# A change to a kernel

A Trainium2 kernel in raw Bass. Each change is traced through the code before it is run; then its result is given, and at the end why.

## The inputs

From the reference program:

~~~python
kernel_name = 'mk_xattn_ffn_d1_seqx_r8_17efa5'
~~~

The reference program's inputs, by name, type and shape:

~~~text
x: float32 [32, 64, 512]
ctx_4096: float32 [32, 64, 512]
L0_xattn_Wq: float32 [64, 64]
L0_xattn_bq: float32 [64]
L0_xattn_Wk: float32 [64, 64]
L0_xattn_bk: float32 [64]
L0_xattn_Wv: float32 [64, 64]
L0_xattn_bv: float32 [64]
L0_xattn_Wo: float32 [64, 64]
L0_xattn_bo: float32 [64]
L0_ffn_qweight: int32 [64, 512]
L0_ffn_qzeros: int32 [4, 64]
L0_ffn_scales: float16 [4, 512]
L0_ffn_g_idx: int32 [512]
L0_ffn_bias: float16 [512]
~~~

## The kernel

This version passes the check below. Parts that the changes do not touch are left out, as marked.

~~~python
from contextlib import ExitStack
import concourse.bass as bass
from concourse import mybir
F32 = mybir.dt.float32
BF16 = mybir.dt.bfloat16
F16 = mybir.dt.float16
I32 = mybir.dt.int32
ALU = mybir.AluOpType
ACT = mybir.ActivationFunctionType
AX = mybir.AxisListType
P = 128
B, C, T = 32, 64, 512
H, WIN = 8, 16
HD = C // H
HH = H // 2
PAIRS = 2
NB = 2 * PAIRS
STEPS = B // NB
QB = 16
KB = 32
NU = T // QB
LEFT = WIN // 2
TP = (NU - 1) * QB + KB
OCT = 8
NQ = NU // 4
NO = NU // OCT
CELLS = OCT * NB
SLOTS = 8
GROUPS, IN_F, OUT_F = 4, 512, 512
NIB = 8
KC = IN_F // P
EPS = 1e-5
MASKED = 1e30
SUM_LAG, NORM_LAG = 2, 3
TURN_LAG, REST_LAG, VALUE_LAG, TAKE_LAG = 4, 5, 6, 7
S_BANKS = 2
FILLED = (2, 6)
ENDING = 5
WARM = 2
LAST_ON_BANK = {0: 6, 1: 7}
LAST_PARTS = (slice(0, 6 * 64), slice(6 * 64, T))
class Step:
    def __init__(self, i, k):
        self.i, self.k = i, k
        self.par = k % 2
    def after(self, per, event=0):
        return self.i * (2 * per) + (self.k * per + event + 1)
    def before(self, per):
        return self.i * (2 * per) + self.k * per
    def shift(self, d):
        return Step(self.i, self.k + d)
def run_steps(eng, step, ending):
    step(Step(0, 0), False, False, True, True)
    step(Step(0, 1), False, True, True, True)
    for k in range(2, STEPS - 1):
        step(Step(0, k), True, True, True, True)
    step(Step(0, STEPS - 1), True, True, True, False, range(ENDING))
    ending(Step(0, STEPS - 1), Step(0, STEPS - 2))
def lagged(s, lag, cur, done, at):
    if s >= lag:
        return [(at, s - lag)] if cur else []
    return [(at.shift(-1), s - lag + SLOTS)] if done else []
def lagged_octet(s, lag, cur, done, at):
    return [(st, k // 2) for st, k in lagged(s, lag, cur, done, at) if k % 2 == 0]
def build(nc, x, ctx_in, wq, bq, wk, bk, wv, bv, wo, bo, qweight, qzeros, scales, g_idx, bias, out):
# ... lines 66 to 68 left out
    with ExitStack() as es:
        def sb(name, shape, dt=F32):
            return es.enter_context(nc.sbuf_tensor(name, shape, dt))
        def ps(name):
            return es.enter_context(nc.psum_tensor(name, [P, 512], F32))
        def sem(name):
            return es.enter_context(nc.semaphore(name))
# ... lines 76 to 79 left out
        rstd, shift, rstd2, shift2 = (sb(name, [P, PAIRS]) for name in ("rstd", "shift", "rstd2", "shift2"))
# ... lines 81 to 89 left out
        v_diag = sb("v_diag", [P, 2, NU, H, NB, HD], F16)
# ... lines 91 to 118 left out
        batch_of_row = sb("batch_of_row", [P, NB])
# ... lines 120 to 126 left out
        def carve(n, dt):
            taken[0] += 2 * n
            return scratch[:, taken[0] - 2 * n:taken[0]].bitcast(dt)
        part_i, part_f = carve(4, I32), carve(4, F32)
        col_i, col_f = carve(P, I32), carve(P, F32)
        ahead, before, beyond = carve(KB, F32), carve(KB, F32), carve(KB, F32)
# ... lines 133 to 136 left out
        s_pair = es.enter_context(nc.psum_tensor("ps_s", [P, 2, 512], F32))
        t_pair = es.enter_context(nc.psum_tensor("ps_t", [P, 2, 512], F32))
        ps_s = [s_pair[:, i, :] for i in range(S_BANKS)]
        ps_t = [t_pair[:, i, :] for i in range(2)]
        ps_o = es.enter_context(nc.psum_tensor("ps_o", [P, 2, 512], F32))
# ... lines 142 to 181 left out
        k_rest = sem("k_rest")
        q_zeroed = [sem(f"q_zeroed{i}") for i in range(2)]
        q_spread = [sem(f"q_spread{i}") for i in range(2)]
        k_zeroed = sem("k_zeroed")
        k_spread = sem("k_spread")
        vt_ready = sem("vt_ready")
        v_rest = sem("v_rest")
        v_diag_ready = sem("v_diag_ready")
        v_diag_first = sem("v_diag_first")
        scored = sem("scored")
        maxed = sem("maxed")
        shifted = sem("shifted")
        exped = sem("exped")
        halved = sem("halved")
        summed = sem("summed")
        inverted = sem("inverted")
        normed = sem("normed")
        turned = sem("turned")
        windowed = sem("windowed")
        p_main = sem("p_main")
        p_rest = sem("p_rest")
        valued = sem("valued")
        att_ready = sem("att_ready")
        wo_done = sem("wo_done")
# ... lines 206 to 219 left out
        N_FFN_LOADS = 3
        N_BIAS_LOADS = 4
        N_LATE_LOADS = 2
        SPREAD = 16 * H
        K_SPREAD = 16 * 2 * PAIRS
        def x_row(at, view):
            if isinstance(at.i, int):
                return view[2 * at.i + at.k]
            return view[bass.ds(at.i * 2 + at.k, 1), :, :, :].rearrange("n p q t -> (n p) q t")
        def bank_of_probs(k):
            return probs[:, k // 2, 4 * (k % 2):4 * (k % 2) + 4, :, :].rearrange("p u b w -> p (u b w)")
        def q_bank(at, pr):
            return ps_o[:, 0, :] if at.k == 0 and pr == 1 else ps_m[0][:, :]
        def k_bank(at, pr):
            return ps_o[:, 1, :] if at.k == 0 and pr == 1 else ps_m[1][:, :]
        def bias_halves(eng, tile, vector):
            for b in range(2):
                eng.dma_start(tile[b * C:(b + 1) * C, :], vector.rearrange("(h c) -> c h", c=HD).unsqueeze(2),
                              allow_slow_non_contiguous=True).then_inc(biases_in, 16)
# ... lines 239 to 248 left out
        def zeros_of_q(half):
            return q_diag[:, 2 * half:2 * half + 2, :, :, :].rearrange("p f u h t -> p (f u h t)").bitcast(F32)
        def zeros_of_k(par):
            return k_diag[par][:, :, :, :, :].rearrange("p q b a t -> p (q b a t)").bitcast(F32)
        def is_last(at):
            return at.k == STEPS - 1
        def turn_bank(at, q):
            return (ps_s if is_last(at) and q >= 6 else ps_t)[q % 2]
        def value_banks(at, o):
            return t_pair if is_last(at) and o == NO - 1 else ps_o
        def pt_of(at, q):
            if is_last(at) and q >= 6:
                return xn[:, q % 2, :].bitcast(F16).rearrange("p (a u c) -> p a u c", a=2, c=P)
            return pt[:, q % 2, :, :, :]
        def out_bank(at, pr):
            return (ps_s if is_last(at) else ps_m)[pr]
        def part_bank(pr, part):
            return (ps_s[pr], ps_o[:, pr, :])[part]
        def x1_of(at, pr):
            return (x_sb if is_last(at) else x1s[at.par])[:, pr, :]
        def x2_of(at, pr):
            return v_parts[1 - at.par][:, pr, 0:2 * T].bitcast(F32) if is_last(at) else x2[:, pr, :]
        def x2t_of(at, pr):
            return c_sb[:, pr, :].bitcast(F16) if is_last(at) else x2t[:, pr, :]
        def ff_of(at, pr):
            return k32[:, pr * T // 2:(pr + 1) * T // 2].bitcast(F16) if is_last(at) else ff16[:, pr, :]
        def of_head(at, o, h):
            rows = slice(h * NB * HD, (h + 1) * NB * HD)
            return (att[at.par][rows, 2 * o:2 * o + 2, :, :].rearrange("p q f (u t) -> p (q f u) t", t=QB),
                    value_banks(at, o)[rows, :, :].rearrange("p q (a h t) -> p (q a) h t", h=HH, t=QB)[:, :, h, :])
        block = es.enter_context(nc.Block())
        @block.sync
        def _(sp):
            def load_x(at):
                if at.k > 0:
                    sp.wait_ge(xn_ready, at.before(2))
                sp.dma_start(x_sb[:, :, :], x_row(at, x_v)).then_inc(x_in, 16)
            def load_c(at):
                if at.k > 0:
                    sp.wait_ge(k_done, at.before(2))
                    sp.wait_ge(v_done, at.before(2))
                sp.dma_start(c_sb[:, :, :], x_row(at, ctx_v)).then_inc(c_in, 16)
            def load_residual(at):
                if at.k > 0:
                    sp.wait_ge(x1_ready, at.before(2))
                sp.dma_start(xr_sb[:, :, :], x_row(at, x_v)).then_inc(xr_in, 16)
            def store(at, pr):
                sp.wait_ge(out_ready, at.after(2, pr))
                sp.dma_start(x_row(at, out_v)[:, pr, :], x1_of(at, pr)).then_inc(stored[pr], 16)
            def spread_q(at, half):
                sp.wait_ge(q_rest, at.after(2, 1))
                if at.k == 0:
                    sp.wait_ge(q_zeroed[half], 1)
                else:
                    sp.wait_ge(scored, at.shift(-1).after(8, 4 * half + 3))
                quarters_of_q(range(2 * half, 2 * half + 2), q_spread[half])
            def quarters_of_q(some, signal):
                rows = slice(some[0], some[-1] + 1)
                for h in range(H):
                    sp.dma_start(q_diag[h:P:H, rows, :, h, :].rearrange("p f u t -> p (f u) t"),
                                 q_parts[h:P:H, rows, :, :, :].rearrange("p f q a (u t) -> p (f q a u) t", t=QB)
                                 ).then_inc(signal, 16)
            def step(at, done2, done, cur, nxt):
                more = at.k + 2 < STEPS
                for s in range(SLOTS):
# ... lines 314 to 328 left out
            def twice(w):
                return w.unsqueeze(0).broadcast_to([2, C, w.shape[1]])
# ... lines 331 to 364 left out
        def _(pool):
# ... lines 366 to 372 left out
            def root(at, mv, var_done, rs, sh, rs_done):
                pool.wait_ge(var_done, at.after(4, 3))
                pool.tensor_tensor(rs[:, :], mv[:, :, 1], minus_half[:, :], ALU.pow).then_inc(rs_done, 1)
                pool.wait_ge(rs_done, at.after(2, 0))
                pool.tensor_tensor(sh[:, :], mv[:, :, 0], rs[:, :], ALU.mult).then_inc(rs_done, 1)
            def rest_of_q(at, pr):
                pool.wait_ge(q_out, at.after(2, pr))
                pool.tensor_tensor(q_parts[:, :, pr, 1, :], q32[:, :].rearrange("p (f t) -> p f t", f=4),
                                   q_parts[:, :, pr, 0, :], ALU.subtract).then_inc(q_rest, 1)
            def rest_of_k(at, pr):
                pool.wait_ge(k_out, at.after(2, pr))
                pool.tensor_tensor(k_parts[:, 1, pr, :], k32[:, :], k_parts[:, 0, pr, :],
                                   ALU.subtract).then_inc(k_rest, 1)
            def outputs(at, pr):
                if at.k == 0 and pr == 0:
                    pool.wait_ge(late_in, 16 * N_LATE_LOADS)
                pool.wait_ge(ff_out, at.after(2, pr))
                pool.tensor_tensor(ff_of(at, pr), ff_of(at, pr), bias_sb[:, :], ALU.add).then_inc(ff_biased, 1)
                pool.wait_ge(ff_biased, at.after(2, pr))
                pool.tensor_tensor(x1_of(at, pr), x1_of(at, pr), ff_of(at, pr), ALU.add).then_inc(out_ready, 1)
            def half_sums(at, o):
                pool.wait_ge(exped, at.after(8, 2 * o + 1))
                if at.k > 0 or o > 0:
                    pool.wait_ge(summed, at.before(NO) + o)
                src = probs[:, o, :, :, :].rearrange("p u b w -> p (u b) w")
                pool.tensor_tensor(half_sum[:, :, :], src[:, :, 0:KB // 2], src[:, :, KB // 2:KB],
                                   ALU.add).then_inc(halved, 1)
            def normalise(at, o):
                pool.wait_ge(inverted, at.after(NO, o))
                src = probs[:, o, :, :, :].rearrange("p u b w -> p (u b) w")
                pool.tensor_tensor(src, src, inv_sum[:, o % 2, :].unsqueeze(2).broadcast_to([P, CELLS, KB]),
                                   ALU.mult).then_inc(normed, 1)
            def step(at, done2, done, cur, nxt, slots=range(SLOTS)):
                for s in slots:
                    if cur and not done and s == 2:
                        root(at.shift(1), mean_var, x_var, rstd, shift, x_rstd)
                    for st, o in lagged_octet(s, SUM_LAG, cur, done, at):
                        half_sums(st, o)
                    if cur and s == 6 and at.k + 2 < STEPS:
                        root(at.shift(2), mean_var, x_var, rstd, shift, x_rstd)
                    for st, o in lagged_octet(s, NORM_LAG, cur, done, at):
                        normalise(st, o)
                    if done2 and nxt and s == 2:
                        outputs(at.shift(-2), 0)
                    if done2 and nxt and s == 6:
                        outputs(at.shift(-2), 1)
                    if done and s == 7:
                        root(at.shift(-1), mean_var2, x1_var, rstd2, shift2, x1_rstd)
                    if nxt and s in (3, 4):
                        rest_of_q(at.shift(1), s - 3)
                    if nxt and s in (4, 5):
                        rest_of_k(at.shift(1), s - 4)
            def root_of_last(pr):
                pool.wait_ge(last_var, 3 * (pr + 1))
                one = slice(pr, pr + 1)
                pool.tensor_tensor(rstd2[:, one], mean_var2[:, pr, 1:2], minus_half[:, one], ALU.pow).then_inc(last_rstd, 1)
                pool.wait_ge(last_rstd, 2 * pr + 1)
                pool.tensor_tensor(shift2[:, one], mean_var2[:, pr, 0:1], rstd2[:, one], ALU.mult).then_inc(last_rstd, 1)
            def ending(last, prev):
                normalise(last, 1)
                half_sums(last, 2)
                normalise(last, 2)
                half_sums(last, 3)
                normalise(last, 3)
                root(prev, mean_var2, x1_var, rstd2, shift2, x1_rstd)
                pool.wait_ge(x2_ready, prev.after(2, 1))
                root_of_last(0)
                root_of_last(1)
# ... lines 441 to 446 left out
        def _(act):
            def normed_rows(pr, src, dst, rs, sh, ready):
                act.activation(dst, src, ACT.Identity, scale=rs[:, pr:pr + 1],
                               bias=sh[:, pr:pr + 1]).then_inc(ready, 1)
            def norm_x(at):
                act.wait_ge(x_rstd, at.after(2, 1))
                act.wait_ge(q_done, at.before(2))
                for pr in range(PAIRS):
                    normed_rows(pr, x_sb[:, pr, :], xn[:, pr, :], rstd, shift, xn_ready)
            def norm_x1(at, pr):
                if is_last(at):
                    act.wait_ge(last_rstd, 2 * (pr + 1))
                    act.wait_ge(v_diag_ready, at.shift(-1).after(2, 1))
                else:
                    act.wait_ge(x1_rstd, at.after(2, 1))
                    if at.k > 0:
                        act.wait_ge(ft_done, at.shift(-1).after(2, pr))
                normed_rows(pr, x1_of(at, pr), x2_of(at, pr), rstd2, shift2, x2_ready)
            def lay_out(tile, n, rows, b):
                return act.activation(tile[rows, b * C:(b + 1) * C], w_rows[rows, n, :], ACT.Copy)
            act.wait_ge(half_ready, 1)
            act.activation(gate[:, :], minus_half[:, 0:1], ACT.Copy).then_inc(warmed, 1)
            bias_halves(act, bq_sb, bq)
            bias_halves(act, bk_sb, bk)
# ... lines 471 to 476 left out
            def weight_turned(n, tile):
                act.wait_ge(w_turned, n + 1)
                src, dst = (ps_s + ps_t)[n][:, 0:P], tile[:, :]
                if n < 2:
                    src = src.rearrange("p (b h c) -> p b h c", b=2, c=HD)
                    dst = dst.rearrange("p (b c h) -> p b h c", b=2, c=HD)
                act.activation(dst, src, ACT.Copy).then_inc(wt_copied, 1)
            weight_turned(0, wq_t)
            weight_turned(1, wk_t)
# ... lines 486 to 490 left out
            op.then_inc(laid, 1)
            def q_taken_out(at, pr):
                act.wait_ge(q_done, at.after(2, pr))
                if at.k == 0:
                    act.activation(q_parts[:, :, pr, 0, :], q_bank(at, pr).rearrange("p (f t) -> p f t", f=4),
                                   ACT.Identity, bias=bq_sb[:, 0:1]).then_inc(q_out, 1)
                    return
                act.wait_ge(q_rest, at.before(2) + pr)
                if at.k > 0 and pr == 0:
                    for half in range(2):
                        act.wait_ge(q_spread[half], at.before(SPREAD))
                act.activation(q32[:, :], ps_m[0][:, :], ACT.Identity, bias=bq_sb[:, 0:1])
                act.activation(q_parts[:, :, pr, 0, :], ps_m[0][:, :].rearrange("p (f t) -> p f t", f=4), ACT.Identity,
                               bias=bq_sb[:, 0:1]).then_inc(q_out, 1)
            def k_taken_out(at, pr):
                act.wait_ge(k_done, at.after(2, pr))
                if at.k == 0:
                    act.activation(k_parts[:, 0, pr, :], k_bank(at, pr), ACT.Identity,
                                   bias=bk_sb[:, 0:1]).then_inc(k_out, 1)
                    return
                act.wait_ge(k_rest, at.before(2) + pr)
                act.activation(k32[:, :], ps_m[1][:, :], ACT.Identity, bias=bk_sb[:, 0:1])
                if at.k > 0 and pr == 0:
                    act.wait_ge(k_spread, at.before(K_SPREAD))
                act.activation(k_parts[:, 0, pr, :], ps_m[1][:, :], ACT.Identity,
                               bias=bk_sb[:, 0:1]).then_inc(k_out, 1)
            def v_half_out(at, half):
                act.wait_ge(v_done, at.after(2, half))
                act.wait_ge(vt_ready, at.before(2))
                act.activation(v_pairs[:, 0, LEFT:LEFT + T, half], ps_m[half][:, :], ACT.Identity,
                               bias=bv_sb[:, half:half + 1]).then_inc(v_out, 1)
            def first_diagonal(at):
                act.wait_ge(vt_ready, at.after(2, 1))
                act.wait_ge(valued, at.before(8))
                blocks = slice(NU // 2, NU)
                src = v_parts[at.par][:, :, :].rearrange("p a (u h c) -> p a u h c", h=H, c=HD)[:, :, blocks]
                for a in range(2):
                    op = act.activation(v_diag[:, a, blocks, :, 0, :], src[:, a], ACT.Copy, scale=batch_of_row[:, 0:1])
                op.then_inc(v_diag_first, 1)
            def exp_bank(at, k):
                act.wait_ge(shifted, at.after(8, k))
                if at.k > 0:
                    act.wait_ge(turned, at.shift(-1).after(8, 2 * (k // 2) + 1))
                act.activation(bank_of_probs(k),
                               ps_s[k % S_BANKS][:, :], ACT.Exp, scale=float(HD) ** -0.5).then_inc(exped, 1)
            def window_bank(at, k):
                act.wait_ge(exped, at.after(8, k))
                act.activation(ps_s[k % S_BANKS][:, :].rearrange("p (c w) -> p c w", w=KB),
                               window[:, :].unsqueeze(1).broadcast_to([P, 16, KB]),
                               ACT.Copy, scale=-1.0).then_inc(windowed, 1)
            def main_of_probs(at, q):
                act.wait_ge(turned, at.after(8, q))
                if (at.k > 0 or q >= 2) and not (is_last(at) and q >= 6):
                    act.wait_ge(valued, at.before(8) + q - 1)
                act.activation(pt_of(at, q)[:, 0, :, :],
                               turn_bank(at, q)[:, :].rearrange("p (u c) -> p u c", c=P), ACT.Copy).then_inc(p_main, 1)
            def take_out(at, o):
                act.wait_ge(valued, at.after(8, 2 * o + 1))
                if o == 0 and at.k > 1:
                    act.wait_ge(wo_done, at.shift(-1).before(2))
                for h in range(HH):
                    op = act.activation(*of_head(at, o, h), ACT.Copy)
                op.then_inc(att_ready, 1)
            def main_of_x2t(at, pr):
                act.wait_ge(ft_done, at.after(2, pr))
                if at.k > 0 and not is_last(at):
                    act.wait_ge(ff_done, at.shift(-1).after(2, pr))
                act.activation(x2t_of(at, pr)[:, 0:T], out_bank(at, pr)[:, :], ACT.Copy).then_inc(ft_main, 1)
            def ffn_out(at, pr):
                act.wait_ge(ff_done, at.after(2, pr))
                if is_last(at):
                    act.wait_ge(k_rest, at.after(2, 1))
                elif at.k > 0:
                    act.wait_ge(out_ready, at.shift(-1).after(2, pr))
                act.activation(ff_of(at, pr), out_bank(at, pr)[:, :], ACT.Copy).then_inc(ff_out, 1)
            def step(at, done2, done, cur, nxt, slots=range(SLOTS)):
                for s in slots:
                    if done2 and s == 1:
                        main_of_x2t(at.shift(-2), 0)
                        main_of_x2t(at.shift(-2), 1)
                    if done2 and s in (2, 3):
                        ffn_out(at.shift(-2), s - 2)
                    if cur and not done and s == 2:
                        norm_x(at.shift(1))
                    if cur and s == 7 and at.k + 2 < STEPS:
                        norm_x(at.shift(2))
                    if nxt and s == 7:
                        window_bank(at, 6)
                    if nxt and s in (3, 4):
                        q_taken_out(at.shift(1), s - 3)
                    if nxt and s in (4, 5):
                        k_taken_out(at.shift(1), s - 4)
                    if nxt and s in (5, 6):
                        v_half_out(at.shift(1), s - 5)
                    if nxt and s == 6:
                        first_diagonal(at)
                    if cur and s == 7:
                        take_out(at, 0)
                    if cur:
                        exp_bank(at, s)
                    for st, o in lagged_octet(s, TAKE_LAG, cur, done, at):
                        if s < 7:
                            take_out(st, o)
                    for st, q in lagged(s, TURN_LAG, cur, done, at):
                        main_of_probs(st, q)
                    if cur and s == 2:
                        window_bank(at, 2)
                    if done and s == 7:
                        norm_x1(at.shift(-1), 0)
                        norm_x1(at.shift(-1), 1)
            def ending(last, prev):
                exp_bank(last, 5)
                take_out(prev, 3)
                main_of_probs(last, 1)
                exp_bank(last, 6)
                main_of_probs(last, 2)
                exp_bank(last, 7)
                take_out(last, 0)
                main_of_probs(last, 3)
                main_of_probs(last, 4)
                take_out(last, 1)
                main_of_probs(last, 5)
                main_of_probs(last, 6)
                main_of_probs(last, 7)
                norm_x1(prev, 0)
                take_out(last, 2)
                norm_x1(prev, 1)
                main_of_x2t(prev, 0)
                take_out(last, 3)
                main_of_x2t(prev, 1)
                ffn_out(prev, 0)
                norm_x1(last, 0)
                norm_x1(last, 1)
                main_of_x2t(last, 0)
                main_of_x2t(last, 1)
                ffn_out(prev, 1)
                ffn_out(last, 0)
                ffn_out(last, 1)
# ... lines 629 to 649 left out
            act.activation(wo_t[:, :, :], ps_t[1][:, :].rearrange("p (n c) -> p n c", c=P),
                           ACT.Copy).then_inc(wt_copied, 1)
            run_steps(act, step, ending)
        @block.vector
        def _(dve):
            counts = {}
            def in_order(signal, *instructions):
                for instruction in instructions:
                    counts[signal.name] = counts.get(signal.name, 0) + 1
                    instruction.then_inc(signal, 1)
                dve.wait_ge(signal, counts[signal.name])
            def statistics(pr, src, st, stats_done):
                dve.bn_stats(st[:, pr, :], src[:, pr, :]).then_inc(stats_done, 1)
            def aggregate(at, st, stats_done, mv, var_done):
                dve.wait_ge(stats_done, at.after(2, 1))
# ... lines 665 to 671 left out
                dve.tensor_scalar(mv[:, :, 1], mv[:, :, 1], EPS, None, ALU.add).then_inc(var_done, 1)
            def moments_x(at):
                dve.wait_ge(x_in, at.before(16) + 16)
                for pr in range(PAIRS):
                    statistics(pr, x_sb, stats, x_stats)
                aggregate(at, stats, x_stats, mean_var, x_var)
            def rest_of_first_q(pr):
                dve.wait_ge(q_out, pr + 1)
                dve.scalar_tensor_tensor(q_parts[:, :, pr, 1, :],
                                         q_bank(Step(0, 0), pr).rearrange("p (f t) -> p f t", f=4), bq_sb[:, 0:1],
                                         q_parts[:, :, pr, 0, :], ALU.add, ALU.subtract).then_inc(q_rest, 1)
            def rest_of_first_k(pr):
                dve.wait_ge(k_out, pr + 1)
                dve.scalar_tensor_tensor(k_parts[:, 1, pr, :], k_bank(Step(0, 0), pr), bk_sb[:, 0:1],
                                         k_parts[:, 0, pr, :], ALU.add, ALU.subtract).then_inc(k_rest, 1)
            def rest_of_v(at, half):
                dve.wait_ge(v_out, at.after(2, half))
                dve.scalar_tensor_tensor(v_pairs[:, 1, LEFT:LEFT + T, half], ps_m[half][:, :],
                                         bv_sb[:, half:half + 1], v_pairs[:, 0, LEFT:LEFT + T, half],
                                         ALU.add, ALU.subtract).then_inc(v_rest, 1)
            def turn_v(at, part):
                dve.wait_ge(v_rest if part else v_out, at.after(2, 1))
                keys = v_pairs[:, part, :, :].rearrange("p t e -> p (t e)").bitcast(I32)
                src = bass.AP(keys.tensor, keys.offset, [keys.ap[0], [QB, NU], [1, KB]])
                dst = v_parts[at.par][:, part, :].bitcast(I32).rearrange("p (u c) -> p u c", c=KB)
                dve.transpose(dst, src).then_inc(vt_ready, 1)
            def v_diagonals(at, part, batches):
                if batches[0] == 0 or part == 1 and batches[0] == 1:
                    dve.wait_ge(vt_ready, at.after(2, 1))
                    dve.wait_ge(valued, at.before(8) - (4 if part == 0 and at.k else 0))
                blocks = slice(part * NU // 2, (part + 1) * NU // 2)
                src = v_parts[at.par][:, :, :].rearrange("p a (u h c) -> p a u h c", h=H, c=HD)[:, :, blocks]
                for b in batches:
                    op = dve.tensor_scalar(v_diag[:, :, blocks, :, b, :], src, batch_of_row[:, b:b + 1], None, ALU.mult)
                if batches[-1] == NB - 1:
                    op.then_inc(v_diag_ready, 1)
            def maxima(at, k):
                dve.wait_ge(scored, at.after(8, k))
                dve.tensor_reduce(row_max[:, k % S_BANKS, :],
                                  ps_s[k % S_BANKS][:, :].rearrange("p (c w) -> p c w", w=KB),
                                  AX.X, ALU.max).then_inc(maxed, 1)
            def invert(at, o):
                dve.wait_ge(halved, at.after(NO, o))
                dve.tensor_reduce(row_sum[:, o % 2, :], half_sum[:, :, :], AX.X, ALU.add).then_inc(summed, 1)
                dve.wait_ge(summed, at.after(NO, o))
                if at.k > 0 or o >= 2:
                    dve.wait_ge(normed, at.before(NO) + o - 1)
                dve.reciprocal(inv_sum[:, o % 2, :], row_sum[:, o % 2, :]).then_inc(inverted, 1)
            def rest_of_probs(at, q):
                dve.wait_ge(p_main, at.after(8, q))
                dve.tensor_tensor(pt_of(at, q)[:, 1, :, :], turn_bank(at, q)[:, :].rearrange("p (u c) -> p u c", c=P),
                                  pt_of(at, q)[:, 0, :, :], ALU.subtract).then_inc(p_rest, 1)
# ... lines 724 to 734 left out
            def moments_x1(at, pr):
                dve.wait_ge(x1_ready, at.after(2, pr))
                statistics(pr, x1s[at.par], stats2, x1_stats)
                if pr == PAIRS - 1:
                    aggregate(at, stats2, x1_stats, mean_var2, x1_var)
            def rest_of_x2t(at, pr):
                dve.wait_ge(ft_main, at.after(2, pr))
                dve.tensor_tensor(x2t_of(at, pr)[:, T:2 * T], out_bank(at, pr)[:, :], x2t_of(at, pr)[:, 0:T],
                                  ALU.subtract).then_inc(ft_out, 1)
            def outputs(at, pr):
                if at.k == STEPS - 3 and pr == 0:
                    dve.wait_ge(out_ready, at.before(2))
                dve.wait_ge(ff_out, at.after(2, pr))
                dve.tensor_tensor(ff_of(at, pr), ff_of(at, pr), bias_sb[:, :], ALU.add).then_inc(ff_biased, 1)
                dve.wait_ge(ff_biased, at.after(2, pr))
                dve.tensor_tensor(x1_of(at, pr), x1_of(at, pr), ff_of(at, pr), ALU.add).then_inc(out_ready, 1)
# ... lines 751 to 764 left out
            def dequantise(c):
                if c == 0:
                    dve.wait_ge(words_in, 16 * KC)
                in_order(dequant, dve.tensor_scalar(words[c], words[c], shift_i[:, 0:1], 15,
                                                    ALU.logical_shift_right, ALU.bitwise_and))
                dve.wait_ge(spread, 2 * c + 1)
                in_order(dequant, dve.tensor_tensor(lev_h, words[c], ps_t[c % 2][:, :], ALU.subtract))
                dve.wait_ge(spread, 2 * c + 2)
                in_order(dequant, dve.tensor_tensor(w_ffn[:, c, :], lev_h, ps_o[:, c % 2, :], ALU.mult))
            def step(at, done2, done, cur, nxt, slots=range(SLOTS)):
                for s in slots:
                    if cur:
                        maxima(at, s)
                    if cur and not done and s < KC - 1:
                        dequantise(s + 1)
                    if done2 and s == 1:
                        rest_of_x2t(at.shift(-2), 0)
                        rest_of_x2t(at.shift(-2), 1)
                    if cur and not done and s == 1:
                        moments_x(at.shift(1))
                    if cur and s == 5 and at.k + 2 < STEPS:
                        moments_x(at.shift(2))
                    if nxt and s == 5:
                        rest_of_v(at.shift(1), 0)
                    if done and s == 0:
                        v_diagonals(at.shift(-1), 1, range(2, 3))
                        rest_of_probs(at.shift(-1), SLOTS - REST_LAG)
                    if done and s == 1:
                        rest_of_probs(at.shift(-1), SLOTS - REST_LAG + 1)
                        v_diagonals(at.shift(-1), 1, range(3, NB))
                    if done and s == 2:
                        turn_v(at, 0)
                        turn_v(at, 1)
                    if cur and s in (3, 4):
                        v_diagonals(at, 0, range(2 * s - 6, 2 * s - 4))
                    for st, o in lagged_octet(s, SUM_LAG, cur, done, at):
                        invert(st, o)
                    if nxt and s == 6:
                        rest_of_v(at.shift(1), 1)
                    for st, q in lagged(s, REST_LAG, cur, done and s > 1, at):
                        rest_of_probs(st, q)
                    if cur and s == 7:
                        v_diagonals(at, 1, range(1, 2))
                    if done and s in (6, 7):
                        residual(at.shift(-1), s - 6)
                        moments_x1(at.shift(-1), s - 6)
            def residual_of_last(last, pr, part):
                cols = LAST_PARTS[part]
                if pr == 0 and part == 0:
                    dve.wait_ge(xr_in, last.before(16) + 16)
                dve.wait_ge(last_out, 2 * part + pr + 1)
                dve.scalar_tensor_tensor(x1_of(last, pr)[:, cols], part_bank(pr, part)[:, cols], bo_sb[:, 0:1],
                                         xr_sb[:, pr, cols], ALU.add, ALU.add).then_inc(last_x1, 1)
                dve.wait_ge(last_x1, 2 * part + pr + 1)
                dve.bn_stats(last_stats[:, pr, part, :], x1_of(last, pr)[:, cols]).then_inc(last_moments, 1)
            def moments_of_last(prev, pr):
                dve.wait_ge(last_moments, 3 + pr)
                dve.wait_ge(x1_rstd, prev.after(2, 1))
                dve.memset(gate[:, :], 0.0)
                dve.bn_aggr(mean_var2[:, pr, :], last_stats[:, pr, :, :].rearrange("p a s -> p (a s)")).then_inc(last_var, 1)
                dve.wait_ge(last_var, 3 * pr + 1)
                dve.tensor_scalar(mean_var2[:, pr, 0:1], mean_var2[:, pr, 0:1], -1.0, None, ALU.mult).then_inc(last_var, 1)
                dve.tensor_scalar(mean_var2[:, pr, 1:2], mean_var2[:, pr, 1:2], EPS, None, ALU.add).then_inc(last_var, 1)
            def ending(last, prev):
                maxima(last, 5)
                rest_of_probs(last, 0)
                v_diagonals(last, 1, range(0, 2))
                maxima(last, 6)
                rest_of_probs(last, 1)
                invert(last, 2)
                maxima(last, 7)
                rest_of_probs(last, 2)
                v_diagonals(last, 1, range(2, NB))
                invert(last, 3)
                rest_of_probs(last, 3)
                residual(prev, 0)
                moments_x1(prev, 0)
                rest_of_probs(last, 4)
                residual(prev, 1)
                moments_x1(prev, 1)
                rest_of_probs(last, 5)
                rest_of_probs(last, 6)
                rest_of_probs(last, 7)
                outputs(prev.shift(-1), 0)
                rest_of_x2t(prev, 0)
                outputs(prev.shift(-1), 1)
                for part in range(2):
                    for pr in range(PAIRS):
                        residual_of_last(last, pr, part)
                        if part == 1:
                            moments_of_last(prev, pr)
                        if part == 1 and pr == 0:
                            rest_of_x2t(prev, 1)
                outputs(prev, 0)
                rest_of_x2t(last, 0)
                rest_of_x2t(last, 1)
                outputs(prev, 1)
                outputs(last, 0)
                outputs(last, 1)
# ... lines 864 to 898 left out
        def _(pe):
            def turn_weight(bank, n, tile):
                return pe.transpose(bank[:, n * P:(n + 1) * P], tile, ident[:, :])
            def idle_products():
                pe.matmul(ps_o[:, 0, :].rearrange("p (n c) -> p n c", c=P), ident[:, :],
                          ident[:, :].unsqueeze(1).broadcast_to([P, 4, P]), start=True, stop=True)
            def turn_first(n, tile):
                pe.wait_ge(laid, n + 1)
                turn_weight((ps_s + ps_t)[n], 0, tile).then_inc(w_turned, 1)
# ... lines 908 to 928 left out
            def bank_free(at, pr):
                if at.k > 0:
                    pe.wait_ge(v_rest, at.shift(-1).after(2, pr))
                if at.k > 2:
                    pe.wait_ge(ff_out, at.shift(-3).after(2, pr))
            def project_q(at, pr):
                pe.wait_ge(xn_ready, at.after(2, pr))
                if pr == 0:
                    bank_free(at, 0)
                elif at.k > 0:
                    pe.wait_ge(q_out, at.after(2, 0))
                pe.matmul(q_bank(at, pr), wq_t[:, :], xn[:, pr, :], start=True, stop=True).then_inc(q_done, 1)
            def project_k(at, pr):
                if pr == 0:
                    pe.wait_ge(c_in, at.before(16) + 16)
                    bank_free(at, 1)
                elif at.k > 0:
                    pe.wait_ge(k_out, at.after(2, 0))
                pe.matmul(k_bank(at, pr), wk_t[:, :], c_sb[:, pr, :], start=True, stop=True).then_inc(k_done, 1)
            def project_v(at, half):
                if at.k > 0:
                    pe.wait_ge(k_out if half else q_out, at.after(2, 1))
                else:
                    pe.wait_ge(k_rest if half else q_rest, 1)
                for pr in range(PAIRS):
                    last = pe.matmul(ps_m[half][pr * 64:pr * 64 + 64, :], wv_t[:, half * 64:half * 64 + 64],
                                     c_sb[:, pr, :], start=True, stop=True)
                last.then_inc(v_done, 1)
            def scores(at, k):
                bank = ps_s[k % S_BANKS]
                if k == 0:
                    pe.wait_ge(k_spread, at.before(K_SPREAD) + K_SPREAD)
                if at.k == 0 and k == 0:
                    pe.wait_ge(q_first, SPREAD)
                elif k in (0, 4) or at.k == 0 and k == 2:
                    pe.wait_ge(q_spread[k // 4], at.before(SPREAD) + SPREAD)
                freed, held = (at, k - S_BANKS) if k >= S_BANKS else (at.shift(-1), LAST_ON_BANK[k])
                if freed.k >= 0 and held in FILLED:
                    pe.wait_ge(windowed, freed.after(len(FILLED), FILLED.index(held)))
                else:
                    if freed.k >= 0:
                        pe.wait_ge(exped, freed.after(8, held))
                    pe.matmul(bank[:, :].rearrange("p (c w) -> p c w", w=KB), minus_ident[:, :],
                              window[:, :].unsqueeze(1).broadcast_to([P, 16, KB]),
                              start=True, stop=False, skip_group_check=True)
                for u in range(4):
                    blk = 4 * k + u
                    for pr in range(PAIRS):
                        cell = (u * PAIRS + pr) * 2 * KB
                        for qp, kp in ((0, 0), (0, 1), (1, 0)):
                            last = pe.matmul(bank[:, cell:cell + 2 * KB].rearrange("p (b w) -> p b w", b=2),
                                             q_diag[:, k // 2, (pr * 2 + qp) * NU // 4 + blk % (NU // 4), :, :]
                                             .rearrange("p h t -> p (h t)"),
                                             k_diag[at.par][:, pr, :, kp, blk * QB:blk * QB + KB],
                                             start=False, stop=False, skip_group_check=True)
                last.then_inc(scored, 1)
            def shift_scores(at, k):
                pe.wait_ge(maxed, at.after(8, k))
                pe.matmul(ps_s[k % S_BANKS][:, :].rearrange("p (c w) -> p c w", w=KB), minus_ident[:, :],
                          row_max[:, k % S_BANKS, :].unsqueeze(2).broadcast_to([P, 16, KB]),
                          start=False, stop=True, skip_group_check=True).then_inc(shifted, 1)
            def turn_probs(at, q):
                pe.wait_ge(normed, at.after(NO, q // 2))
                if is_last(at) and q >= 6:
                    pe.wait_ge(exped, at.after(8, q))
                elif at.k > 0 or q >= 2:
                    pe.wait_ge(p_rest, at.before(8) + q - 1)
                else:
                    pe.wait_ge(dequant, 3 * KC - 1 - 3 * (1 - q))
                for j in range(4):
                    last = pe.transpose(turn_bank(at, q)[:, j * P:(j + 1) * P],
                                        probs[:, q // 2, 4 * (q % 2) + j, :, :].rearrange("p b w -> p (b w)"),
                                        ident[:, :])
                last.then_inc(turned, 1)
            def values(at, q):
                if q in (0, NQ // 2):
                    pe.wait_ge(v_diag_ready, at.after(2, q // (NQ // 2)))
                if q == NQ // 2 and not is_last(at):
                    pe.wait_ge(v_diag_first, at.after(1))
                pe.wait_ge(p_rest, at.after(8, q))
                if (at.k > 0 or q >= 2) and not (is_last(at) and q >= 6):
                    pe.wait_ge(att_ready, at.before(NO) + q // 2)
                elif q == 0:
                    pe.wait_ge(dequant, 3 * KC)
                for half in range(2):
                    for j in range(4):
                        cell = (half * 4 + j) * 64
                        terms = ((0, 0), (0, 1), (1, 0))
                        for n, (vp, pp) in enumerate(terms):
                            last = pe.matmul(value_banks(at, q // 2)[:, q % 2, cell:cell + 64],
                                             v_diag[:, vp, 4 * q + j, half * HH:(half + 1) * HH, :, :]
                                             .rearrange("p h b c -> p (h b c)"),
                                             pt_of(at, q)[:, pp, j, half * 64:half * 64 + 64],
                                             start=n == 0, stop=n == len(terms) - 1)
                last.then_inc(valued, 1)
            def project_out(at, pr, nxt, quads=range(NQ)):
                pe.wait_ge(att_ready, at.after(NO, quads[-1] // 2))
                if is_last(at):
                    pe.wait_ge(p_rest, at.after(8, 6 + pr))
                elif nxt:
                    pe.wait_ge(v_rest, at.shift(2).after(2, pr))
                else:
                    pe.wait_ge(ff_out, at.shift(-1).after(2, pr))
                some = slice(quads[0], quads[-1] + 1)
                for half in range(2):
                    bank = part_bank(pr, quads[0] // 6) if is_last(at) else out_bank(at, pr)
                    last = pe.matmul(bank[:, quads[0] * 64:(quads[-1] + 1) * 64], wo_t[:, 2 * pr + half, :],
                                     att[at.par][:, some, half, :], start=half == 0, stop=half == 1)
                last.then_inc(last_out if is_last(at) else wo_done, 1)
            def turn_x2(at, pr):
                pe.wait_ge(x2_ready, at.after(2, pr))
                for c in range(KC):
                    last = pe.transpose(out_bank(at, pr)[:, c * P:(c + 1) * P], x2_of(at, pr)[:, c * P:(c + 1) * P], ident[:, :])
                last.then_inc(ft_done, 1)
            def feed_forward(at, pr):
                pe.wait_ge(ft_out, at.after(2, pr))
                for n in range(2 * KC):
                    last = pe.matmul(out_bank(at, pr)[:, :], x2t_of(at, pr)[:, n * P:(n + 1) * P], w_ffn[:, n % KC, :],
                                     start=n == 0, stop=n == 2 * KC - 1)
                last.then_inc(ff_done, 1)
            def step(at, done2, done, cur, nxt, slots=range(SLOTS)):
                for s in slots:
                    if cur and not done and s in (1, 2):
                        spread_groups(s + 1)
                    for st, q in lagged(s, VALUE_LAG, cur, done, at):
                        values(st, q)
                    if cur:
                        shift_scores(at, s)
                    for st, q in lagged(s, TURN_LAG, cur, done, at):
                        turn_probs(st, q)
                    if cur and s < SLOTS - 1:
                        scores(at, s + 1)
                    if done2 and s == 0:
                        turn_x2(at.shift(-2), 0)
                        turn_x2(at.shift(-2), 1)
                    if nxt and s == SLOTS - 1:
                        scores(at.shift(1), 0)
                    if done2 and s in (1, 2):
                        feed_forward(at.shift(-2), s - 1)
                    if nxt and s in (2, 3):
                        project_q(at.shift(1), s - 2)
                    if nxt and s in (3, 4):
                        project_k(at.shift(1), s - 3)
                    if nxt and s in (4, 5):
                        project_v(at.shift(1), s - 4)
                    if done and s in (5, 6):
                        project_out(at.shift(-1), s - 5, nxt)
            def ending(last, prev):
                values(prev, 7)
                shift_scores(last, 5)
                turn_probs(last, 1)
                scores(last, 6)
                values(last, 0)
                shift_scores(last, 6)
                turn_probs(last, 2)
                scores(last, 7)
                values(last, 1)
                shift_scores(last, 7)
                project_out(prev, 0, False)
                turn_probs(last, 3)
                values(last, 2)
                turn_probs(last, 4)
                project_out(prev, 1, False)
                values(last, 3)
                turn_probs(last, 5)
                turn_probs(last, 6)
                turn_probs(last, 7)
                values(last, 4)
                values(last, 5)
                turn_x2(prev, 0)
                values(last, 6)
                values(last, 7)
                for quads in (range(0, 6), range(6, NQ)):
                    for pr in range(PAIRS):
                        project_out(last, pr, False, quads)
                turn_x2(prev, 1)
                feed_forward(prev, 0)
                feed_forward(prev, 1)
                turn_x2(last, 0)
                turn_x2(last, 1)
                feed_forward(last, 0)
                feed_forward(last, 1)
# ... lines 1111 to 1129 left out
_INS = ['x', 'ctx_4096', 'L0_xattn_Wq', 'L0_xattn_bq', 'L0_xattn_Wk', 'L0_xattn_bk', 'L0_xattn_Wv', 'L0_xattn_bv',
        'L0_xattn_Wo', 'L0_xattn_bo', 'L0_ffn_qweight', 'L0_ffn_qzeros', 'L0_ffn_scales', 'L0_ffn_g_idx',
        'L0_ffn_bias']
def kernel(**inputs):
# ... lines 1134 to 1139 left out
    for name in _INS:
        a = _np.ascontiguousarray(inputs[name])
        arrays[f"in_{name}"] = a
        args.append(nc.dram_tensor(f"in_{name}", a.shape, _mybir.dt.from_np(a.dtype), kind="ExternalInput").ap())
    result = nc.dram_tensor("result", (B, C, T), F32, kind="ExternalOutput").ap()
# ... lines 1145 to 1148 left out
~~~

## The check

Each version is built for the chip and then run in the instruction-level simulator with its race detector on. The run must end, and the outputs must be finite and agree with the reference within bounds. A version can fail by a data race, a semaphore race, a deadlock, NaN or inf, wrong values, a read of memory that it has not written, or a refusal by the build. The simulator fills memory that was never written with NaN and refuses most reads of bytes that still belong to an earlier tile.

## Change 1, to the kernel above

~~~diff
--- before.py
+++ after.py
@@ -188,6 +188,7 @@
         v_rest = sem("v_rest")
         v_diag_ready = sem("v_diag_ready")
         v_diag_first = sem("v_diag_first")
+        v_diag_aside = sem("v_diag_aside")
         scored = sem("scored")
         maxed = sem("maxed")
         shifted = sem("shifted")
@@ -418,10 +419,11 @@
                         outputs(at.shift(-2), 1)
                     if done and s == 7:
                         root(at.shift(-1), mean_var2, x1_var, rstd2, shift2, x1_rstd)
-                    if nxt and s in (3, 4):
-                        rest_of_q(at.shift(1), s - 3)
-                    if nxt and s in (4, 5):
-                        rest_of_k(at.shift(1), s - 4)
+                    sooner = 0 if done else 1
+                    if nxt and s + sooner in (3, 4):
+                        rest_of_q(at.shift(1), s + sooner - 3)
+                    if nxt and s + sooner in (4, 5):
+                        rest_of_k(at.shift(1), s + sooner - 4)
             def root_of_last(pr):
                 pool.wait_ge(last_var, 3 * (pr + 1))
                 one = slice(pr, pr + 1)
@@ -519,14 +521,15 @@
                 act.wait_ge(vt_ready, at.before(2))
                 act.activation(v_pairs[:, 0, LEFT:LEFT + T, half], ps_m[half][:, :], ACT.Identity,
                                bias=bv_sb[:, half:half + 1]).then_inc(v_out, 1)
-            def first_diagonal(at):
+            def diagonal(at, part, b, signal):
                 act.wait_ge(vt_ready, at.after(2, 1))
-                act.wait_ge(valued, at.before(8))
-                blocks = slice(NU // 2, NU)
+                if at.k > 0:
+                    act.wait_ge(valued, at.before(8) - (0 if part else 4))
+                blocks = slice(part * NU // 2, (part + 1) * NU // 2)
                 src = v_parts[at.par][:, :, :].rearrange("p a (u h c) -> p a u h c", h=H, c=HD)[:, :, blocks]
                 for a in range(2):
-                    op = act.activation(v_diag[:, a, blocks, :, 0, :], src[:, a], ACT.Copy, scale=batch_of_row[:, 0:1])
-                op.then_inc(v_diag_first, 1)
+                    op = act.activation(v_diag[:, a, blocks, :, b, :], src[:, a], ACT.Copy, scale=batch_of_row[:, b:b + 1])
+                op.then_inc(signal, 1)
             def exp_bank(at, k):
                 act.wait_ge(shifted, at.after(8, k))
                 if at.k > 0:
@@ -570,20 +573,21 @@
                         main_of_x2t(at.shift(-2), 1)
                     if done2 and s in (2, 3):
                         ffn_out(at.shift(-2), s - 2)
-                    if cur and not done and s == 2:
+                    sooner = 0 if done else 1
+                    if cur and not done and s == 1:
                         norm_x(at.shift(1))
                     if cur and s == 7 and at.k + 2 < STEPS:
                         norm_x(at.shift(2))
                     if nxt and s == 7:
                         window_bank(at, 6)
-                    if nxt and s in (3, 4):
-                        q_taken_out(at.shift(1), s - 3)
-                    if nxt and s in (4, 5):
-                        k_taken_out(at.shift(1), s - 4)
-                    if nxt and s in (5, 6):
-                        v_half_out(at.shift(1), s - 5)
+                    if nxt and s + sooner in (3, 4):
+                        q_taken_out(at.shift(1), s + sooner - 3)
+                    if nxt and s + sooner in (4, 5):
+                        k_taken_out(at.shift(1), s + sooner - 4)
+                    if nxt and s + sooner in (5, 6):
+                        v_half_out(at.shift(1), s + sooner - 5)
                     if nxt and s == 6:
-                        first_diagonal(at)
+                        diagonal(at, 1, 0, v_diag_first)
                     if cur and s == 7:
                         take_out(at, 0)
                     if cur:
@@ -595,6 +599,8 @@
                         main_of_probs(st, q)
                     if cur and s == 2:
                         window_bank(at, 2)
+                    if at.k == 0 and s < 2:
+                        diagonal(at, 0, s, v_diag_aside)
                     if done and s == 7:
                         norm_x1(at.shift(-1), 0)
                         norm_x1(at.shift(-1), 1)
@@ -696,7 +702,7 @@
                 dst = v_parts[at.par][:, part, :].bitcast(I32).rearrange("p (u c) -> p u c", c=KB)
                 dve.transpose(dst, src).then_inc(vt_ready, 1)
             def v_diagonals(at, part, batches):
-                if batches[0] == 0 or part == 1 and batches[0] == 1:
+                if batches[0] == (int(not is_last(at)) if part else 2 if at.k == 0 else 0):
                     dve.wait_ge(vt_ready, at.after(2, 1))
                     dve.wait_ge(valued, at.before(8) - (4 if part == 0 and at.k else 0))
                 blocks = slice(part * NU // 2, (part + 1) * NU // 2)
@@ -775,13 +781,13 @@
                 for s in slots:
                     if cur:
                         maxima(at, s)
+                    if cur and not done and s == 0:
+                        moments_x(at.shift(1))
                     if cur and not done and s < KC - 1:
                         dequantise(s + 1)
                     if done2 and s == 1:
                         rest_of_x2t(at.shift(-2), 0)
                         rest_of_x2t(at.shift(-2), 1)
-                    if cur and not done and s == 1:
-                        moments_x(at.shift(1))
                     if cur and s == 5 and at.k + 2 < STEPS:
                         moments_x(at.shift(2))
                     if nxt and s == 5:
@@ -795,8 +801,10 @@
                     if done and s == 2:
                         turn_v(at, 0)
                         turn_v(at, 1)
-                    if cur and s in (3, 4):
+                    if done and cur and s in (3, 4):
                         v_diagonals(at, 0, range(2 * s - 6, 2 * s - 4))
+                    if cur and not done and s in (3, 4):
+                        v_diagonals(at, 0, range(s - 1, s))
                     for st, o in lagged_octet(s, SUM_LAG, cur, done, at):
                         invert(st, o)
                     if nxt and s == 6:
@@ -1003,6 +1011,8 @@
             def values(at, q):
                 if q in (0, NQ // 2):
                     pe.wait_ge(v_diag_ready, at.after(2, q // (NQ // 2)))
+                if at.k == 0 and q == 0:
+                    pe.wait_ge(v_diag_aside, 2)
                 if q == NQ // 2 and not is_last(at):
                     pe.wait_ge(v_diag_first, at.after(1))
                 pe.wait_ge(p_rest, at.after(8, q))
@@ -1065,12 +1075,13 @@
                         scores(at.shift(1), 0)
                     if done2 and s in (1, 2):
                         feed_forward(at.shift(-2), s - 1)
-                    if nxt and s in (2, 3):
-                        project_q(at.shift(1), s - 2)
-                    if nxt and s in (3, 4):
-                        project_k(at.shift(1), s - 3)
-                    if nxt and s in (4, 5):
-                        project_v(at.shift(1), s - 4)
+                    sooner = 0 if done else 1
+                    if nxt and s + sooner in (2, 3):
+                        project_q(at.shift(1), s + sooner - 2)
+                    if nxt and s + sooner in (3, 4):
+                        project_k(at.shift(1), s + sooner - 3)
+                    if nxt and s + sooner in (4, 5):
+                        project_v(at.shift(1), s + sooner - 4)
                     if done and s in (5, 6):
                         project_out(at.shift(-1), s - 5, nxt)
             def ending(last, prev):
~~~

### Trace

1. The diff, hunk by hunk.
 - New semaphore `v_diag_aside`.
 - Pool: `sooner` is 1 only when `done` is false, so in step 0 alone `rest_of_q`/`rest_of_k` of step 1 move one slot earlier (q32, k32, q_parts, k_parts, q_rest, k_rest).
 - ACT: `first_diagonal` becomes `diagonal(at, part, b, signal)` on v_diag and v_parts.
 - ACT step: in step 0 `norm_x(1)` moves from slot 2 to 1; q, k and v take-outs move one slot earlier.
 - ACT: step 0, slots 0 and 1 write part 0, batches 0 and 1, signalling `v_diag_aside`.
 - DVE: the condition for the two waits in `v_diagonals` changes.
 - DVE: `moments_x(1)` goes to slot 0, before `dequantise(1)`.
 - DVE: in step 0 only batches 2 and 3 of part 0 are written.
 - PE: `values(0,0)` waits `v_diag_aside` 2; project_q/k/v of step 1 move one slot earlier.

2. Does the earlier statistics chain close a cycle? DVE slot 0 is `maxima(0,0)`, then `moments_x(1)` waiting `x_in` 32. `load_x` of step 1 waits `xn_ready` 2, which step 0's rows give. Pool has no work in slots 0 and 1 of step 0, so `root(1)` is its first item, waiting `x_var` 8. ACT slot 1 `norm_x(1)` waits `x_rstd` 4 and `q_done` 2. PE slot 1 `project_q(1,0)` waits `xn_ready` 3 and `v_rest` 1. The chain runs DVE slot 0, Pool slot 2, ACT slot 1, PE slot 1, with no edge back to a later item.

3. Can statistics of step 1 overwrite mean_var, rstd or shift while step 0 uses them? `maxima(0,0)` waits `scored` 1, which follows project_q(0), which follows `xn_ready`, after ACT read rstd and shift. `moments_x(1)` comes after that wait on DVE. The unseen middle of `aggregate` is not needed for this order.

4. Projection and take-out of q in step 0. PE slot 1 issues `shift_scores(0,1)`, `scores(0,2)` (exped 1), then `project_q(1,0)`. ACT slot 2 `q_taken_out(1,0)` waits `q_done` 3, `q_rest` 2, and `q_spread[0]`, `q_spread[1]` at 128 each: step 0's spreads, whose waits inside `spread_q` are only on q_rest and q_zeroed. It gives `q_out` 3. PE slot 2 `project_q(1,1)` waits that. Pool slot 2 issues root, `half_sums(0,0)` (exped 2, met at ACT slot 1), then `rest_of_q(1,0)` (q_out 3), giving `q_rest` 3. ACT slot 3 `q_taken_out(1,1)` waits q_done 4 and q_rest 3, both available.

5. K and V of step 1. PE slot 2 `project_k(1,0)` waits c_in 32 and v_rest 2; `load_c(1)` waits k_done 2 and v_done 2 only. Its place in the sync queue is left out. ACT slot 3 waits k_done 3, k_rest 2 and k_spread 64, giving k_out 3. PE slot 3 `project_k(1,1)` waits k_out 3, then `project_v(1,0)` waits q_out 4, given at ACT slot 3. Pool slot 3 does `normalise(0,0)`, `rest_of_q(1,1)`, `rest_of_k(1,0)`, so k_rest reaches 3 for ACT slot 4. PE slot 4 `project_v(1,1)` waits k_out 4. ACT slots 4 and 5 run `v_half_out` on v_done 3 and 4, plus vt_ready 2. Every wait is met by an earlier item.

6. Does ACT waiting there stall scores into a circle? `exp_bank(0,2)` at ACT slot 2 follows `q_taken_out(1,0)`, whose producer is PE slot 1. PE slot 2 `shift_scores(0,2)` needs `maxima(0,2)`, behind DVE `dequantise(2)`, whose spread group 2 is issued at PE slot 1 before project_q(1,0). `invert(0,0)` follows `dequantise(3)`, fed by `spread_groups(3)` at the head of PE slot 2. `normalise(0,0)` therefore has its input. No ring forms from the printed waits.

7. PSUM banks ps_m. `project_q(1,0)` writes ps_m[0] after v_rest 1, the DVE's last read of V. `project_q(1,1)` follows q_out 3; `project_v(1,0)` follows q_out 4. ps_m[1] is likewise guarded by v_rest 2, k_out 3 and k_out 4. Pool reads only q32 and k32, which the q_rest and k_rest waits protect. This matches the Trainium skill's PSUM rule that accesses by two engines to one bank and quadrant must be kept apart by semaphores.

8. v_pairs: is it overwritten too early? `v_half_out(1,·)` waits `vt_ready` 2, after both turns of step 0. `rest_of_v` on DVE slots 5 and 6 waits v_out 3 and 4. The earlier ACT slots leave this guarded.

9. v_diag coverage for step 0, part 0. ACT writes batch 0 at slot 0 and batch 1 at slot 1; DVE writes `range(2, 3)` and `range(3, 4)`, the last giving v_diag_ready 1. PE `values(0,0)` waits v_diag_ready 1 and aside 2 (one increment per call, after its two `a` halves on the FIFO engine). Values 1 to 3 follow on PE. Part 1 keeps batch 0 on ACT and 1, 2, 3 on DVE. Step 1 uses range(0,2) and range(2,4). Every batch is present.

10. The conditional in `v_diagonals`. Part 0: first batch 2 in step 0, else 0. Part 1: first batch 1, or 0 in the last step, where the ending uses range(0,2). Each set's first call waits vt_ready and valued. For a middle step k=3, part 0 waits valued 20 and part 1 waits 24, as required for PE's previous reads. ACT `diagonal(at,1,0)` with k>0 waits before(8), unchanged; dropping it at k=0 removes a wait for zero.

11. Could step 1 overwrite ACT's part 0 work unordered? DVE step 1 waits valued 4, after PE waited aside 2. The rewrite of v_parts[0] by `turn_v` of step 2 comes still later on DVE, after that wait.

12. Are the sources of the new ACT writes ready? `vt_ready` 2 comes from DVE before step 0, since DVE's printed step turns V only when `done`. batch_of_row is a [P,1] scale as before; its writer is left out. At ACT slot 0, `exp_bank(0,0)` already follows `maxima(0,0)`, so DVE's opening work is behind it.

13. Does v_diag still serve as scratch at slot 0? `scratch` has 2-byte elements, and `words[c]` and `lev_h` are used as views, by `dequantise` through DVE slot 2. Their backing tensors are left out. If they lay in part 0 of v_diag, ACT's slot 0 write would race. The printed lines do not place them there.

14. Weighing: no printed wait is circular, banks are guarded, and every new v_diag cell is awaited. The riskiest access is ACT's write of part 0 at slots 0 and 1, closed towards PE by `pe.wait_ge(v_diag_aside, 2)`. The remaining doubt is an unseen alias, which would appear as a data race. The forecast is a pass.

Verdict before the run: it passes the check (chance of passing: 70 in 100).

### Result

The version passed the check.

## Why change 1 passed

A near version failed with a data race:

~~~text
RaceCondition: Single-core race (core 0)
READ(v_diag) without proper synchronization with prior op WRITE(v_diag) which is DVE instruction #431, but this READ is only synchronized with DVE instructions through #427.
Prior Instruction I-2547 : DVE TensorScalarPtr out=[dt.float16@v_diag_set+4104:[[16384, 128], [8192, 2], [32, 128], [1, 8]]] in=[dt.float16@v_parts1_set+1024:[[4096, 128], [2048, 2], [1, 1024]], dt.float32@batch_of_row_set+1:[[4, 128], [1, 1]]] op0=AluOpType.mult reverse0=False op1=AluOpType.bypass reverse1=False apply_transpose=False is_tensor_scalar_addr=False is_scalar_tensor_tensor=False is_tensor_tensor_scan=False negate_second_output=False 
[cut]
~~~

From that version to this one (the hunks that bear on the fault; 4 others are left out):

~~~diff
--- before.py
+++ after.py
@@ -703,5 +703,5 @@
                 dve.transpose(dst, src).then_inc(vt_ready, 1)
             def v_diagonals(at, part, batches):
-                if batches[0] == (1 if part else 2 if at.k == 0 else 0):
+                if batches[0] == (int(not is_last(at)) if part else 2 if at.k == 0 else 0):
                     dve.wait_ge(vt_ready, at.after(2, 1))
                     dve.wait_ge(valued, at.before(8) - (4 if part == 0 and at.k else 0))
~~~

The easiest place to break is the start of the last step's second-half v_diag write. In the middle steps ACT writes part 1, batch 0 and DVE begins at batch 1. The last step has no ACT call, so the DVE ending starts with `v_diagonals(last, 1, range(0, 2))`.

The test `int(not is_last(at)) if part` gives 0 there, so DVE takes both waits. `valued` must reach 7 × 8 = 56, the count after `values(prev, 7)`.

The near version tested `1 if part`. `range(0, 2)` did not match, so both waits were skipped. The preceding `rest_of_probs(last, 0)` implies only `valued` 55, through ACT's `at.before(8) + q - 1`. `values(prev, 7)` could still be reading.

The message fits. I-2547 writes offset 4104 = 4096 + 8, which is part 1, batch 1, from `v_parts1`, an odd step. The reader is synchronised with DVE only through #427, while the write is #431. The cut message does not name the reader; it is likely `values(prev, 7)`, reading blocks 28 to 31. The missing `vt_ready` wait did not matter, since DVE had met it at part 0.

The deciding rule, from the message, is that an access must be synchronised with a conflicting one. The wait arithmetic is from the code.

The trace in hindsight. The forecast was right. Step 10 decided it: it noted that part 1 starts at "0 in the last step, where the ending uses range(0,2)", and that the first call then waits. Recounted, that wait is `valued` 56; the step worked only k=3 (20 and 24). No step that the verdict rests on is false; step 7 is too narrow where it says Pool reads only `q32` and `k32`, since `rest_of_q` and `rest_of_k` also read part 0 of `q_parts` and `k_parts`. Step 14 ranked ACT's early write as riskiest, while the near version broke at the ending's DVE write.

Step 13 left open whether the scratch views share part 0 of `v_diag`; the pass shows no race there in the simulator. Steps 4 and 5 rested on left-out sync-queue lines for step 0's spreads and the place of `load_c(1)`, step 12 on the unseen writer of `batch_of_row`; the run ended without a fault from them. Chip behaviour is not run.

To carry over. When a change moves a wait to the first call of a batch sequence, list the first batch index of every caller, the separate last-step ending included, and check that each one still triggers the wait for the previous step's readers.
